# A change to a kernel

A Trainium2 kernel in raw Bass. Each change is traced through the code before it is run; then its result is given, and at the end why.

## The inputs

The reference program's inputs, by name, type and shape:

~~~text
x: float32 [4, 1024, 256]
ctx_768: float32 [4, 64, 192]
L0_xattn_Wq1: float32 [256, 1024]
L0_xattn_Wk1: float32 [256, 1024]
L0_xattn_Wv1: float32 [256, 1024]
L0_xattn_Wo1: float32 [1024, 256]
L0_xattn_bo1: float32 [256]
L0_xattn_Wq2: float32 [256, 1024]
L0_xattn_Wk2: float32 [192, 1024]
L0_xattn_Wv2: float32 [192, 1024]
L0_xattn_Wo2: float32 [1024, 256]
L0_xattn_bo2: float32 [256]
L0_xattn_Wp: float32 [256, 2048]
L0_xattn_bp: float32 [2048]
L0_xattn_W2: float32 [1024, 256]
L0_xattn_b2: float32 [256]
L0_xattn_g1: float32 [256]
L0_xattn_be1: float32 [256]
L0_xattn_g2: float32 [256]
L0_xattn_be2: float32 [256]
L0_xattn_g3: float32 [256]
L0_xattn_be3: float32 [256]
~~~

## The kernel

This version passes the check below. Parts that the changes do not touch are left out, as marked.

~~~python
from collections import namedtuple
from contextlib import ExitStack
import concourse.bass as bass
from concourse import mybir
from concourse.alu_op_type import AluOpType as ALU
F32 = mybir.dt.float32
F32R = mybir.dt.float32r
ACT = mybir.ActivationFunctionType
AX = mybir.AxisListType
PART = 128
BANK = 512
EPS = 1e-5
SEMAPHORES = """
    x_first_loaded x_loaded0 x_loaded1 cols1_loaded cols_loaded ctx_loaded wkv2_loaded0 wkv2_loaded1 wkv2_loaded2 wkv2_loaded3 rests_loaded0 rests_loaded1 rests_loaded2 rests_loaded3 wqk_loaded wv_loaded wq2_loaded wo2_loaded
    wo1_loaded rows_loaded bp_loaded keys2_stored values2_stored keys2_loaded values2_loaded wp_loaded w2_loaded
    xf_loaded0 xf_loaded1 xf_loaded2 xf_loaded3 x1_stored x2_stored y_stored
# ... lines 17 to 25 stand in the diff
class Waits:
    def __init__(self, engine):
        self.engine, self.seen = engine, {}
    def wait_ge(self, semaphore, value):
        if self.seen.get(semaphore.name, 0) < value:
            self.engine.wait_ge(semaphore, value)
            self.seen[semaphore.name] = value
def numbered(keys):
    return {key: i + 1 for i, key in enumerate(keys)}
def block_kernel(nc, x, ctx, Wq1, Wk1, Wv1, Wo1, bo1, Wq2, Wk2, Wv2, Wo2, bo2, Wp, bp, W2, b2,
                 g1, be1, g2, be2, g3, be3, out):
    B, N, DIM = x.shape
    M, CD = ctx.shape[1:]
    INNER = Wq1.shape[1]
    DH = 64
    HEADS = INNER // DH
    HB = HEADS // 2
    HA = HEADS // 4
    SCALE = DH ** -0.5
    FF = W2.shape[0]
    KT = DIM // PART
    PAIRS = HEADS // 2
    TILES = N // PART
    CHUNKS = N // BANK
    TPC = BANK // PART
# ... lines 51 to 57 left out
    PRING = PAIRS + 1
# ... lines 59 to 61 left out
    TERMS = ((0, 0), (0, 1), (1, 0))
    FIRST = ((0, 0),)
    stack = ExitStack()
    with stack:
        def sb(name, shape, dt=F32):
            return stack.enter_context(nc.sbuf_tensor(name, shape, dt))
        def ps(name, shape):
            return stack.enter_context(nc.psum_tensor(name, shape, F32))
        def overlay(*specs):
            with ExitStack() as scope:
                return [scope.enter_context(nc.sbuf_tensor(n, [PART, *shape], dt)) for n, shape, dt in specs]
        ident = sb("ident", [PART, PART])
        eps = sb("eps", [PART, 1])
        fetched = sb("fetched", [PART, B + 2])
        cols = sb("cols", [PART, 6, KT])
        bp_col = sb("bp_col", [PART, 2 * FT])
        rows = sb("rows", [PART, 3, DIM])
# ... lines 79 to 85 stand in the diff
        sd = sb("sd", [PART, NT])
        rs1 = sb("rs1", [PART, TILES])
        rs2 = sb("rs2", [PART, NT])
        rs3 = sb("rs3", [PART, NT])
        negmean = sb("negmean", [PART, TILES])
        nmax = sb("nmax", [PART, 2, TPC, CHUNKS])
        pick = sb("pick", [PART, PART], F32R)
# ... lines 93 to 120 stand in the diff
        _, wo1_last, oT_last_hi, _, oT_last_lo = overlay(
            ("before_vT", [(PRING + TILES) * N], F32), ("wo1_last", [2, PAIRS, DIM], F32R),
            ("oT_last_hi", [PAIRS, PART], F32R), ("acc_between", [N], F32), ("oT_last_lo", [PAIRS, PART], F32R))
        wo1_hi = wv[:, :, :, :].rearrange("p w k n -> p (w k n)")
        _, wo1_in = overlay(
            ("kept_all", [(PRING + TILES) * N + TILES * BANK + (2 * ARING + 5) * BANK + 8 * N + PART
                          + 10 * KT * PART + 3 * KT * BANK], F32), ("wo1_in", [PAIRS, DIM], F32))
        _, wo1_made = overlay(("oT_first", [PRING - 2, N], F32), ("wo1_made", [PAIRS, DIM], F32R))
        (wkv2, wkv2_rest, _, wq2, wq2T, _, keys2, kv2, wo2, ctx_sb, ctxT) = overlay(
# ... lines 130 to 134 left out
            ("oT_last", [N], F32),
# ... lines 136 to 140 left out
        (values2,) = overlay(("values2", [B // 2, PAIRS, 2, DIM], F32))
        QF = 2 * FF // 4
        (wp0, wp1, wp2, wp3, _, crossB, valuesB_lo, turned_lo0, turned_lo1, w2, _, turned_lo2, _, valuesA, valuesA_lo, _,
         crossA, probs0, probs1, probs2, nmax2, lsum2, rsum2, _, turned0, turned1, turned2, valuesB) = overlay(
            *((f"wp{q}", [2, KT, 2, QF // 2], F32R) for q in range(4)),
            ("oT_rest", [N], F32),
# ... lines 147 to 163 left out
        (wp0_in, wp1_in, wp2_in, wp3_in, _, w2_in) = overlay(
            *((f"wp{q}_in", [2, KT, 2, QF // 2], F32) for q in range(4)), ("before_w2", [9 * N], F32),
            ("w2_in", [2, FT, DIM], F32))
# ... lines 167 to 170 left out
        (_, uT0, _, uT1, _, gate, _, u_full) = overlay(
            ("wp_kept", [9 * N], F32),
            ("uT0", [2, FT, BANK], F32R),
            ("w2_kept", [7 * N], F32),
            ("uT1", [2, FT, BANK], F32R),
            ("crossA_kept", [N], F32),
# ... lines 177 to 184 left out
        banks = {"S0a": SC[0][:, 0:BANK], "S0b": SC[0][:, BANK:], "S1a": SC[1][:, 0:BANK],
                 "S1b": SC[1][:, BANK:], "T0": FS[:, 0:BANK], "T1": FS[:, BANK:], "PV": PX[:, 0:BANK], "PJ": PX[:, BANK:]}
# ... lines 187 to 190 left out
        x1_dram = nc.dram_tensor("x_middle1", (B - 1, PART, TILES, DIM), F32, kind="Internal").ap()
        x2_dram = nc.dram_tensor("x_middle2", (NCH // 2, PART, TPC, DIM), F32, kind="Internal").ap()
# ... lines 193 to 204 left out
        rows_of_a, rows_of_v = numbered(ROWS_A), numbered(key for key in TURNS if key not in ROWS_A)
        def full_by_a(key, k):
            return key[0] == 1 and key[1] < CHUNKS or k == 0 and (key not in ROWS_A or key[1] % 2)
        full_a = numbered((key, k) for key in TURNS for k in range(KT) if full_by_a(key, k))
        full_v = numbered((key, k) for key in TURNS for k in range(KT) if not full_by_a(key, k))
        stat_of = numbered(
# ... lines 211 to 214 left out
            + [key for i in range(NT + 3) for key in
               [(3, i - 3)] * (i >= 3) + [(2, TILES * (B - 1) + i)] * (i < TILES)])
        root_of = numbered([(1, 0), (1, B)] + [(1, b) for b in range(1, B)] + [(2, 0), (2, B - 1), (2, B), (3, 0), (3, 1)])
        root2 = {cc: root_of[(2, 0) if ORDER[cc // CHUNKS] < B - 1 else (2, B - 1 + cc % CHUNKS)] for cc in range(NCH)}
        bias_of = numbered([(1, t) for t in range(NT)] + [(2, i) for i in range(NT)])
# ... lines 220 to 225 stand in the diff
        def turned_by(key, k=KT - 1):
            return KT * turn_of[key] + k + 1
        def xf_loads(n):
            return n // 4 + (1 if n % 4 < CHUNKS else 0) - (1 if n >= NCH else 0)
        def weights_of(P):
            c = (P % PAIRS) * PART
            return slice(c, c + PART)
        CTX_BANKS = ("S0a", "S0b", "S1a", "S1b", "PV", "PJ")
        TURN_BANKS = ("T0", "T1", "PV", "PJ")
        WQ2_BANKS = ("PV", "PJ", "S1a", "S1b")
        def fold_banks(n):
            return CTX_BANKS[2 * n % 6], CTX_BANKS[2 * n % 6 + 1]
        PASS_BANKS = (("T0", "T1"), ("PV", "PJ"))
# ... lines 239 to 244 left out
        def slot(C):
            P, c = divmod(C, CHUNKS)
            (b, n), D = divmod(C, BC), C // (4 * CHUNKS)
            jobs, between = [], []
            if n - BC + 4 in range(CHUNKS if b + 1 < B else 1):
                between += [("ln", next_norm(b, n - BC + 4), k) for k in range(KT)]
            if C % (4 * CHUNKS) == 4 * CHUNKS - 1 and D + 1 < GROUPS:
# ... lines 252 to 262 stand in the diff
        def out1_tiles(C):
            b, n = divmod(C, BC)
            return [(b - 1, TPC * (n - 1) + t) for t in range(TPC)] if b and n in (1, 2) else []
        def ring_pieces(b):
            first = PAIRS * b % PRING
            m = min(PAIRS, PRING - first)
            return [(slice(first, first + m), slice(0, m))] + [(slice(0, PAIRS - m), slice(m, PAIRS))] * (m < PAIRS)
# ... lines 270 to 279 left out
        def _(e):
            need = Waits(e)
            free = dict.fromkeys(banks, ((s.const, 0),))
# ... lines 283 to 286 left out
            def turn_half(key, k, bank):
                need.wait_ge(*rows_there(key))
                need.wait_ge(s.const, 3)
# ... lines 290 to 294 left out
                free[bank] = ((s.hT_lo, turned_by(key, k)),)
            def turn_norm(key, through=("T0", "T1")):
                for k, bank in enumerate(through):
                    turn_half(key, k, bank)
            def normed(key):
                need.wait_ge(s.hT_hi, turned_by(key))
                need.wait_ge(s.hT_lo, turned_by(key))
# ... lines 302 to 308 stand in the diff
                        bank = TURN_BANKS[2 * a + k]
                        need.wait_ge(s.ctx_loaded, 16)
                        need.wait_ge(s.const, 3)
                        bank_free(bank)
                        e.transpose(banks[bank][0:rows_k, 0:PART], ctx_sb[:, a, k * PART:k * PART + rows_k],
                                    ident[:, :]).then_inc(s.ctx_turned, 1)
                        free[bank] = ((s.ctx_copied, 2 * a + k + 1),) + (((s.ctx_copied_a, a + 1),) if k else ())
            def context_products(g):
                need.wait_ge(s.ctx_copied, 4)
# ... lines 318 to 324 left out
                need.wait_ge(s.ctx_copied_a, 2)
                need.wait_ge(rests_loaded[g], 32)
                for n in range(4 * g, 4 * g + 4):
                    i, p = CTX_ORDER[n]
                    bank = CTX_BANKS[n % 6]
                    r = slice(n % 2 * CREST, (n % 2 + 1) * CREST)
# ... lines 331 to 333 left out
                    free[bank] = ((s.kv2_a, n + 1),)
# ... lines 335 to 346 left out
            def fold_keys(p):
                need.wait_ge(s.wq2T_in, KT)
                need.wait_ge(s.wq2T_in_v, KT if p >= 4 else 0)
                need.wait_ge(s.kv2_a, ctx_of[0, p])
# ... lines 351 to 357 left out
                for semaphore, bank in zip((s.keys2_v, s.keys2_a), fold_banks(p)):
                    free[bank] = ((semaphore, p + 1),)
            def fold_values(n):
# ... lines 361 to 363 left out
                for o in range(2):
                    p = 2 * half + o
                    need.wait_ge(s.kv2_a, ctx_of[1, p])
# ... lines 367 to 371 left out
                for head, bank in enumerate(fold_banks(n % 2)):
                    free[bank] = ((s.values2_a, 2 * n + head + 1),)
            def project_qk(P, u, bank="PJ"):
                kind, c = (1 if u < 2 else 0), u % 2
# ... lines 376 to 378 left out
                for i, (w, h) in enumerate(TERMS):
                    for k in range(KT):
                        last = e.matmul(banks[bank], wqk[:, P % 2, w, kind, k, :],
# ... lines 382 to 384 left out
                free[bank] = ((s.split_lo, qk_of[P, u]),)
            def project_v(D, jt, bank="PJ"):
# ... lines 387 to 389 left out
                for i, (h, w) in enumerate(TERMS):
                    for k in range(KT):
                        last = e.matmul(banks[bank], hT[:, h, k, jt * PART:(jt + 1) * PART], wv[:, w, k, :],
                                        start=(i == k == 0), stop=(i == 2 and k == KT - 1))
                last.then_inc(s.v_projected, 1)
                free[bank] = ((s.v_copied, TILES * D + jt + 1),)
            def first_score(C, t, half, head):
                P, c = C // CHUNKS, C % CHUNKS
                bank = PASS_BANKS[head][half]
                need.wait_ge(s.split_hi, qk_of[P, 2 + c])
                need.wait_ge(s.split_hi, qk_of[P, half])
# ... lines 401 to 408 stand in the diff
            def score(R, part, head):
# ... lines 410 to 415 stand in the diff
                        need.wait_ge(s.split_lo, qk_of[P, u])
# ... lines 417 to 428 stand in the diff
                D, p = C // (4 * CHUNKS), C // CHUNKS % 4
                need.wait_ge(s.v_copied, TILES * D + jt + 1)
                need.wait_ge(s.exponential, R + 1)
                bank = products_bank(C)
                if jt == 0:
                    bank_free(bank)
                for head in range(2):
                    c0 = p * PART + head * DH
                    last = e.matmul(banks[bank][head * DH:(head + 1) * DH, :], vT[:, v_slot(D, jt), c0:c0 + DH],
                                    pT[:, jt, head, :], start=(jt == 0), stop=(jt == TILES - 1))
                last.then_inc(s.attended, 1)
                if jt == TILES - 1:
                    free[bank] = ((s.oT_written, C + 1),)
# ... lines 442 to 448 left out
            def out1_whole(b, t, bank):
# ... lines 450 to 452 left out
                for p in range(PAIRS):
                    last = e.matmul(banks[bank][:, 0:DIM], oT[:, (PAIRS * b + p) % PRING, t * PART:(t + 1) * PART],
# ... lines 455 to 576 left out
            for p in range(PAIRS):
                if p == 5:
                    turn_half((1, 1), 1, "T1")
# ... lines 580 to 586 left out
            for i in range(TILES):
                project_v(0, i, ("S0a", "S0b", "S1a", "S1b")[i % 4])
            project_qk(0, 3, "PJ")
            project_qk(1, 0, "S1a")
            project_qk(1, 2, "S1b")
            for C in range(NC):
# ... lines 593 to 599 stand in the diff
                        for head in range(2):
                            first_score(*next_part(C + 1, jt), head)
                for jt in range(TILES):
                    attend(TILES * C + jt)
                whole_array(slot(C))
            for i in range(NT + 3):
# ... lines 606 to 619 left out
                elif i < TILES:
# ... lines 621 to 629 left out
                    if f == 5 and c + 1 < NCH:
                        turn_norm((3, c + 1))
                    if c and f % 2 == 1:
                        ffn_down(c - 1, f // 2)
        @block.vector
# ... lines 635 to 642 stand in the diff
            def stats1(b, t):
                if b == 0 and t < TPC:
                    need.wait_ge(s.x_first_loaded, 16)
                else:
                    need.wait_ge(x_loaded[b % 2], 16 * (b // 2 + 1))
                ln_stats(xres[:, b % 2, t, :], mv1[:, t, :], (1, TILES * b + t))
            def ln_inverse(rs, root):
                need.wait_ge(s.ln_root, root_of[root])
                e.reciprocal(rs, sd[:, 0:rs.shape[-1]]).then_inc(s.ln_rstd, 1)
            def negate_means(mv, b):
                need.wait_ge(s.ln_turned, KT * CHUNKS * b)
                e.tensor_scalar(negmean[:, :], mv, -1.0, None, ALU.mult).then_inc(s.ln_negated, 1)
            def ln_rows(key, root, src, mv, rs, slots=range(TPC)):
                need.wait_ge(s.ln_rstd, root)
                need.wait_ge(s.ln_turned, KT * turn_of[key])
                for j in slots:
                    e.tensor_scalar(xn[:, j, :], src(j), mv[:, j, 0:1], rs[:, j:j + 1],
                                    ALU.subtract, ALU.mult).then_inc(s.ln_rows, 1)
            def norm1(i):
                t0 = i * TPC
                ln_rows((1, i), root_of[1, B * i], lambda j: xres[:, 0, t0 + j, :], mv1[:, t0:t0 + TPC], rs1[:, t0:t0 + TPC])
            def norm2(i, slots):
                t0 = TILES * ORDER[i // CHUNKS] + TPC * (i % CHUNKS)
                need.wait_ge(xf_loaded[i % 4], 16 * xf_loads(i))
                ln_rows((2, i), root2[i], lambda j: xf[:, i % 4, j, :], mv2[:, t0:t0 + TPC], rs2[:, t0:t0 + TPC], slots)
            def norm3(i, slots=range(TPC)):
                t0 = TPC * FORDER[i]
                need.wait_ge(xf_loaded[i % 4], 16 * xf_loads(NCH + i))
                ln_rows((3, i), root_of[3, int(t0 >= NT - TILES)], lambda j: xf[:, i % 4, j, :], mv3[:, t0:t0 + TPC],
                        rs3[:, t0:t0 + TPC], slots)
            def turn_half(key, k, bank):
                hi, lo = (hT[:, w, k, key[1] % 2 * BANK:(key[1] % 2 + 1) * BANK] for w in range(2))
                need.wait_ge(s.hT_hi, turned_by(key, k))
                if (key, k) in full_v:
                    need.wait_ge(s.cols_loaded, 64)
                    which = key[0] - 1
                    e.tensor_scalar(banks[bank], banks[bank], cols[:, 2 * which, k:k + 1],
                                    cols[:, 2 * which + 1, k:k + 1], ALU.mult, ALU.add).then_inc(s.hT_full_v, 1)
                    need.wait_ge(s.hT_full_v, full_v[key, k])
                else:
                    need.wait_ge(s.hT_full, full_a[key, k])
                e.tensor_tensor(lo, banks[bank], hi.bitcast(F32), ALU.subtract).then_inc(s.hT_lo, 1)
            def turn_norm(key, through=("T0", "T1")):
                for k, bank in enumerate(through):
                    turn_half(key, k, bank)
            def context_turn():
                bpt = PART // M
                for a in range(2):
                    for k, rows_k in ((0, PART), (1, CREST)):
                        need.wait_ge(s.ctx_turned, 2 * a + k + 1)
                        e.tensor_copy(ctxT[0:rows_k, k, a * bpt:(a + 1) * bpt, :],
                                      banks[TURN_BANKS[2 * a + k]][0:rows_k, 0:PART].rearrange("p (b m) -> p b m", b=bpt)
                                      ).then_inc(s.ctx_copied, 1)
            def fold_keys(p):
                need.wait_ge(s.keys2_product, p + 1)
                need.wait_ge(s.ctx_product, 2 * PAIRS)
                e.tensor_scalar(keys2[:, :, :, p * PART:p * PART + DH],
                                banks[fold_banks(p)[0]].rearrange("p (k b m) -> p b k m", k=KT, b=B), SCALE, None, ALU.mult
                                ).then_inc(s.keys2_v, 1)
            def turn_wq2():
                for k in range(KT):
# ... lines 704 to 716 stand in the diff
                e.tensor_reduce(nmax[:, head, t, half:half + 1], banks[PASS_BANKS[head][half]], AX.X, ALU.max,
                                negate=True).then_inc(s.row_max, 1)
            def gather_max(C):
                need.wait_ge(s.row_max, passed(C, TPC - 1, CHUNKS - 1, 1))
                need.wait_ge(s.max_turned, C)
                need.wait_ge(s.maxima_zeroed, 1)
                e.tensor_reduce(maxima[:, :, 0:TPC], nmax[:, :, :, :], AX.X, ALU.min).then_inc(s.max_in, 1)
            def turn_max(C):
                need.wait_ge(s.max_in, C + 1)
                need.wait_ge(s.const, 8)
                need.wait_ge(s.shift_in, C)
                for head in range(2):
                    for q in range(0, PART, SQUARE):
                        last = e.transpose(maxima_T[head * DH:head * DH + SQUARE, q:q + SQUARE],
                                           maxima[q:q + SQUARE, head, :])
                last.then_inc(s.max_turned, 1)
            def fold_sums(C):
                need.wait_ge(s.probs_added, (TILES - 1) * (C + 1))
                need.wait_ge(s.summed, C)
                e.tensor_reduce(folded[:, :], acc[:, C % ARING].rearrange("p h (b n) -> p (h b) n", n=SQUARE), AX.X, ALU.add,
                                apply_transpose=True).then_inc(s.acc_folded, 1)
            def invert_sums(C, bank):
                need.wait_ge(s.summed, C + 1)
                for head in range(2):
                    r = slice(head * DH, (head + 1) * DH)
# ... lines 742 to 747 left out
            def split_wo1(q):
                hi, lo = (w[:, 2 * q:2 * q + 2, :] for w in (wo1_made, wo1))
                need.wait_ge(s.wo1_made_a, q + 1)
                e.tensor_tensor(lo, wo1_in[:, 2 * q:2 * q + 2, :], hi.bitcast(F32), ALU.subtract).then_inc(s.wo1_lo, 1)
# ... lines 752 to 768 left out
            def split_keys(k, half):
                hi, lo = (keys_hl[0][:, w, k, half * BANK:(half + 1) * BANK] for w in range(2))
# ... lines 771 to 781 left out
            def exponential2(i):
# ... lines 783 to 794 left out
                need.wait_ge(s.shift_in, NC)
                e.tensor_tensor(P3[:, HB:], s3[:, HB:], nm[:, HB:].unsqueeze(2).to_broadcast([PART, HB, M]), ALU.add
                                ).then_inc(s.soft_sub, 1)
            def turn2(i):
# ... lines 799 to 801 left out
                for half in range(2):
                    hi, lo = (part[:, 4 * half:4 * half + 4, :].rearrange("p j n -> p (j n)") for part in turned[i % 3])
                    need.wait_ge(s.p2T_a, 2 * i + half + 1)
                    e.tensor_tensor(lo, banks[f"T{half}"], hi.bitcast(F32), ALU.subtract).then_inc(s.p2T_v, 1)
# ... lines 806 to 813 left out
            def ffn_up(c, f):
# ... lines 815 to 819 left out
                e.scalar_tensor_tensor(u_full[:, i % 3, :], banks[("S0b", "S1b")[f % 2]], bp_col[:, f:f + 1],
                                       gate[:, i % 4, :], ALU.add, ALU.mult).then_inc(s.gated, 1)
# ... lines 822 to 824 left out
                e.tensor_tensor(uT[c % 2][:, 1, f, :], u_full[:, i % 3, :], uT[c % 2][:, 0, f, :].bitcast(F32),
                                ALU.subtract).then_inc(s.u_lo, 1)
# ... lines 827 to 928 left out
        def _(e):
            need = Waits(e)
            def ln_root(var, root, stat):
                need.wait_ge(s.ln_agg, stat_of[stat])
                need.wait_ge(s.const, 4)
                need.wait_ge(s.ln_rstd, root_of[root] - 1)
                e.activation(sd[:, 0:var.shape[-1]], var, ACT.Sqrt, bias=eps[:, 0:1]).then_inc(s.ln_root, 1)
            def norm_rows(key, src, rs, t0):
                need.wait_ge(s.ln_negated, key[1] // CHUNKS if key[0] == 1 else B)
                need.wait_ge(s.ln_rstd, root_of[key[0], key[1] // CHUNKS])
                need.wait_ge(s.ln_turned, KT * turn_of[key])
                n = TPC * (rows_of_a[key] - 1)
                for j in range(TPC):
                    e.activation(xn[:, j, :], src(j), ACT.Identity, bias=negmean[:, t0 + j:t0 + j + 1]
                                 ).then_inc(s.ln_centred, 1)
                for j in range(TPC):
                    need.wait_ge(s.ln_centred, n + j + 1)
                    e.activation(xn[:, j, :], xn[:, j, :], ACT.Copy, scale=rs[:, t0 + j:t0 + j + 1]
                                 ).then_inc(s.ln_rows_a, 1)
# ... lines 948 to 954 left out
            def hT_free(key):
                norm, i = key
                if norm == 1 and i >= CHUNKS:
                    b = i // CHUNKS
                    need.wait_ge(s.qk_projected, qk_of[PAIRS * b - 1, 2 + i % CHUNKS])
                    need.wait_ge(s.v_projected, GROUPS_B * TILES * b)
                elif norm == 2 and i < CHUNKS:
                    need.wait_ge(s.qk_projected, qk_of[PAIRS * B - 1, 2 + i])
# ... lines 963 to 969 left out
            def turn_half(key, k, bank):
# ... lines 971 to 976 left out
                e.activation(hT[:, 0, k, c * BANK:(c + 1) * BANK], banks[bank], ACT.Identity, bias=b, scale=g
                             ).then_inc(s.hT_hi, 1)
                if (key, k) in full_a:
                    need.wait_ge(s.hT_hi, turned_by(key, k))
                    e.activation(banks[bank], banks[bank], ACT.Identity, bias=b, scale=g).then_inc(s.hT_full, 1)
# ... lines 982 to 984 left out
            def context_turn():
                bpt = PART // M
                for a in range(2):
                    need.wait_ge(s.ctx_copied, 2 * a + 2)
                    e.copy(ctxT[CREST:PART, 1, a * bpt:(a + 1) * bpt, :],
                           banks[TURN_BANKS[2 * a + 1]][0:CREST, 0:PART].rearrange("p (b m) -> p b m", b=bpt)
                           ).then_inc(s.ctx_copied_a, 1)
            def context_product(n):
                i, p = CTX_ORDER[n]
                need.wait_ge(s.ctx_product, n + 1)
                e.copy(kv2[:, i, p, :], banks[CTX_BANKS[n % 6]][:, 0:B * M]).then_inc(s.kv2_a, 1)
            def turn_wq2():
                for k in range(KT):
                    need.wait_ge(s.wq2_turned, 2 * k + 1)
                    e.copy(wq2T[:, 0:4, k * PART:(k + 1) * PART],
                           banks[WQ2_BANKS[2 * k]].rearrange("p (j n) -> p j n", j=4)).then_inc(s.wq2T_in, 1)
            def fold_keys(p):
                need.wait_ge(s.keys2_product, p + 1)
                need.wait_ge(s.ctx_product, 2 * PAIRS)
                e.activation(keys2[:, :, :, p * PART + DH:(p + 1) * PART],
                             banks[fold_banks(p)[1]].rearrange("p (k b m) -> p b k m", k=KT, b=B), ACT.Copy, scale=SCALE
                             ).then_inc(s.keys2_a, 1)
            def fold_values(n):
                half, b2 = divmod(n, B // 2)
                need.wait_ge(s.values2_product, n + 1)
                need.wait_ge(s.keys2_product, PAIRS)
                for head, bank in enumerate(fold_banks(n % 2)):
# ... lines 1012 to 1023 stand in the diff
                need.wait_ge(s.values2_product, PAIRS // 2 * (B // 2))
                if D:
                    need.wait_ge(s.attended, (4 * CHUNKS * D - 1) * TILES + jt + 1)
                e.copy(vT[:, v_slot(D, jt), :], banks[bank]).then_inc(s.v_copied, 1)
            def exponential(R):
                jt = R % TILES
                need.wait_ge(s.scored, 2 * R + 2)
# ... lines 1031 to 1034 left out
                e.activation(pT[:, jt].rearrange("p h n -> p (h n)"), SC[R % 2][:, :], ACT.Exp
                             ).then_inc(s.exponential, 1)
            def make_shift(C):
                need.wait_ge(s.max_turned, C + 1)
                need.wait_ge(s.mask_made, 1)
                need.wait_ge(s.scored, 2 * TILES * C)
                for t in range(TPC):
                    last = e.activation(shift[:, t * PART:(t + 1) * PART], maxima_T[:, :], ACT.Copy,
                                        scale=mask[:, t:t + 1])
                last.then_inc(s.shift_in, 1)
            def write_oT(C):
# ... lines 1046 to 1053 left out
                e.copy(oT[:, P % PRING, c * BANK:(c + 1) * BANK], banks[products_bank(C)]).then_inc(s.oT_written, 1)
            def split_wo1(q):
                need.wait_ge(s.wo1_loaded, 16)
                need.wait_ge(s.values2_stored, 16)
                e.copy(wo1_made[:, 2 * q:2 * q + 2, :], wo1_in[:, 2 * q:2 * q + 2, :]).then_inc(s.wo1_made_a, 1)
# ... lines 1059 to 1085 left out
            def split_keys(j, k):
                hi, lo = (keys_hl[j % 2][:, w, k, :] for w in range(2))
                need.wait_ge(s.keys2_loaded, 16 * (j + 1))
                e.copy(hi, lo.bitcast(F32)).then_inc(s.keys2_hi, 1)
            def split_values(j, half):
                hi, lo = (part[:, 4 * half:4 * half + 4, :] for part in values[j % 2])
# ... lines 1092 to 1094 left out
                e.copy(hi, lo.bitcast(F32)).then_inc(s.values2_hi, 1)
            def exponential2(i):
# ... lines 1097 to 1101 left out
                need.wait_ge(s.scored, 2 * ROUNDS)
                need.wait_ge(s.shift_in, NC)
# ... lines 1104 to 1116 left out
            def ffn_up(c, f):
# ... lines 1118 to 1126 left out
                e.copy(uT[c % 2][:, 0, f, :], u_full[:, i % 3, :]).then_inc(s.u_hi, 1)
            def fetch_table(function, n):
                need.wait_ge(s.const, 4)
# ... lines 1130 to 1213 left out
        def _(e):
            need = Waits(e)
            def split_weights(raw, hi, lo, semaphore, n):
                e.tensor_scalar(hi, raw, 1.0, 1.0, ALU.mult, ALU.mult).then_inc(semaphore, 1)
                need.wait_ge(semaphore, 2 * n + 1)
                e.tensor_tensor(lo, raw, hi.bitcast(F32), ALU.subtract).then_inc(semaphore, 1)
# ... lines 1220 to 1249 left out
            def add_probs(R):
                C, jt = R // TILES, R % TILES
                total = acc[:, C % ARING]
                need.wait_ge(s.exponential, R + 1)
                if jt == 1:
                    need.wait_ge(s.acc_folded, C - ARING + 1 if C >= ARING else 0)
                    e.tensor_tensor(total, pT[:, jt - 1], pT[:, jt], ALU.add).then_inc(s.probs_added, 1)
                else:
                    need.wait_ge(s.probs_added, (TILES - 1) * C + jt - 1)
                    e.tensor_tensor(total, total, pT[:, jt], ALU.add).then_inc(s.probs_added, 1)
            def scale_oT(C):
                there = oT[:, C // CHUNKS % PRING, C % CHUNKS * BANK:(C % CHUNKS + 1) * BANK]
                need.wait_ge(s.sum_inverse, C + 1)
                need.wait_ge(s.oT_written, C + 1)
                e.tensor_tensor(there, there, sums[:, C % 2, :], ALU.mult).then_inc(s.oT_scaled, 1)
            def split_oT(C, b, t):
                j = t % TPC
                hi, lo = oT_parts[t % 2]
# ... lines 1268 to 1277 left out
            def split_last(t):
# ... lines 1279 to 1282 left out
                for there, pairs in ring_pieces(b):
                    last = e.tensor_tensor(oT_last_lo[:, pairs, :], oT[:, there, t * PART:(t + 1) * PART],
                                           oT_last_hi[:, pairs, :].bitcast(F32), ALU.subtract)
                last.then_inc(s.oT_lo, 1)
            def scale2(i):
                P3 = probs[i % 3][:, :].rearrange("p (h m) -> p h m", h=HEADS)
                need.wait_ge(s.soft_inverse, i + 1)
                e.tensor_tensor(P3, P3, rsum2[:, i % 2, :].unsqueeze(2).to_broadcast([PART, HEADS, M]), ALU.mult
                                ).then_inc(s.scaled2, 1)
            def split_keys(j, k, half):
                hi, lo = (keys_hl[j % 2][:, w, k, half * BANK:(half + 1) * BANK] for w in range(2))
                need.wait_ge(s.keys2_hi, KT * j + k + 1)
                last = e.tensor_tensor(lo, lo.bitcast(F32), hi.bitcast(F32), ALU.subtract)
                if half:
                    last.then_inc(s.keys2_lo, 1)
            def split_values(j, half):
                hi, lo = (part[:, 4 * half:4 * half + 4, :] for part in values[j % 2])
                need.wait_ge(s.values2_hi, 2 * j + half + 1)
                e.tensor_tensor(lo, lo.bitcast(F32), hi.bitcast(F32), ALU.subtract).then_inc(s.values2_lo, 1)
            def split_ffn(n):
                q, f4 = n // 2, FT // 4
                need.wait_ge(s.wp_loaded, 16 * 8)
                need.wait_ge(s.w2_loaded, 16)
                if n % 2:
                    part = slice(q * f4, (q + 1) * f4)
                    split_weights(w2_in[:, 1, part], w2[:, 0, part], w2[:, 1, part], s.ffn_split, n)
# ... lines 1309 to 1315 stand in the diff
                            pattern=[[-1, PART]], channel_multiplier=1).then_inc(s.const, 1)
            e.memset(eps[:, :], EPS).then_inc(s.const, 1)
            e.memset(maxima_T[:, :], 0.0).then_inc(s.const, 1)
            e.memset(pick[:, :].bitcast(F32), 0.0).then_inc(s.const, 1)
            need.wait_ge(s.const, 6)
            for r in (0, DH):
                e.memset(pick[r:r + TPC, :].bitcast(F32), 1.0).then_inc(s.const, 1)
            need.wait_ge(s.const, 8)
            e.tensor_tensor(mask[:, :], ident[:, 0:TPC], ident[:, DH:DH + TPC], ALU.add).then_inc(s.mask_made, 1)
# ... lines 1325 to 1334 left out
            need.wait_ge(s.const, 8)
# ... lines 1336 to 1341 left out
            for C in range(NC):
                (P, c), (b, n) = divmod(C, CHUNKS), divmod(C, BC)
# ... lines 1344 to 1379 left out
        def _(e):
# ... lines 1381 to 1418 left out
            for i, w in enumerate((Wk2, Wv2)):
                for half in range(2):
                    part = slice(half * INNER // 2, (half + 1) * INNER // 2)
                    rest = slice(half * INNER // 4, (half + 1) * INNER // 4)
                    e.dma_start(wkv2[:, i, part], w[0:PART, part]).then_inc(wkv2_loaded[2 * i + half], 16)
# ... lines 1424 to 1445 left out
            need.wait_ge(s.keys2_a, PAIRS)
            need.wait_ge(s.keys2_v, PAIRS)
            e.dma_start(keys2_dram, keys2[:, :, :, :].rearrange("p b k n -> p b (k n)")).then_inc(s.keys2_stored, 16)
            need.wait_ge(s.values2_a, PAIRS * (B // 2))
            e.dma_start(values2_dram, values2[:, :, :, :, :]).then_inc(s.values2_stored, 16)
            load_x(1)
            for P in range(B * PAIRS):
# ... lines 1453 to 1469 left out
                if P % PAIRS == 1 and b:
# ... lines 1471 to 1473 left out
                    need.wait_ge(s.ln_agg, stat_of[2, TILES * b - 1])
# ... lines 1475 to 1481 left out
            need.wait_ge(s.scored, 2 * ROUNDS - 4 * TILES)
            load_keys2(0)
            need.wait_ge(s.scored, 2 * ROUNDS)
            need.wait_ge(s.shift_in, NC)
# ... lines 1486 to 1500 left out
            for i in range(NCH // 2):
# ... lines 1502 to 1510 left out
                need.wait_ge(s.ln_agg, stat_of[3, TPC * (i + 1) - 1])
                load_x1(i + NCH // 2)
            for i in range(NCH):
                b, t0 = ORDER[FORDER[i] // CHUNKS], FORDER[i] % CHUNKS * TPC
                pieces = [slice(0, TPC)] if i + 1 < NCH else [slice(j, j + 1) for j in range(TPC)]
                for part in pieces:
                    need.wait_ge(s.y_added, TPC * i + part.stop)
                    e.dma_start(out[b, (t0 + part.start) * PART:(t0 + part.stop) * PART, :].rearrange(
                        "(t p) d -> p t d", p=PART), xf[:, i % 4, part]).then_inc(s.y_stored, 16)
# ... lines 1520 to 1545 left out
~~~

## The check

Each version is built for the chip and then run in the instruction-level simulator with its race detector on. The run must end, and the outputs must be finite and agree with the reference within bounds. A version can fail by a data race, a semaphore race, a deadlock, NaN or inf, wrong values, a read of memory that it has not written, or a refusal by the build. The simulator fills memory that was never written with NaN and refuses most reads of bytes that still belong to an earlier tile. The race detector takes semaphore waits and drains, with what follows from them, as order. Queue order serves between TensorE's matmuls and transposes, except in the row-tile case below; on another engine it does not order a compute instruction's write after an earlier compute instruction's read, whatever the distance. It also counts as data races, when nothing orders them, two engines on one PSUM bank and 32-partition quadrant, reads included; two matmuls from different row tiles of one tiling mode into one bank and quadrant; and two Pool instructions in which different Q7 cores both read or both write the same 16 partitions, the cores being counted from each operand's start partition. A wait on an engine's compute instruction covers its earlier compute instructions. Most reads of SBUF or PSUM bytes last written under another tensor's name are refused, padding included.

## Change 1, to the kernel above

~~~diff
--- before.py
+++ after.py
@@ -17,9 +17,9 @@
     const mask_made quads_made maxima_zeroed wqk_split wv_split ffn_split probs_added bias_added bias3_added scaled2 keys2_lo
     ctx_turned ctx_product wq2_turned keys2_product values2_product ln_turned qk_projected v_projected first_scored0 first_scored1
     scored attended acc_folded summed out1_product scored2 turned2 out2_product up_product down_product
-    ctx_copied wq2T_in_v keys2_v ln_stats ln_agg ln_rstd ln_rows ln_negated hT_full_v hT_lo split_lo row_max max_in max_turned
+    ctx_copied wq2T_in_v keys2_v ln_stats ln_agg ln_rstd ln_rows ln_negated hT_full_v hT_lo keys_changed split_lo row_max max_in max_turned
     sum_inverted sum_inverse oT_scaled oT_hi oT_lo wo1_made_a wo1_lo wo1_stored wo1_lo_stored wo1_hi wo1_again wo1_last x1_added x2_added soft_max soft_sub soft_sum soft_inverse p2T_v gated u_lo y_added
-    ln_root ln_centred ln_rows_a hT_hi hT_full ctx_copied_a kv2_a wq2T_in keys2_a values2_a split_hi v_copied shift_in exponential oT_written
+    ln_root ln_centred ln_rows_a hT_hi hT_full ctx_copied_a kv2_a wq2T_in keys2_a values2_a keys_rounded keys_copied split_hi v_copied shift_in exponential oT_written
     keys2_hi keys2_lo_v exp2_first exp2 p2T_a gelu u_hi values2_hi values2_lo
 """
 Semaphores = namedtuple("Semaphores", SEMAPHORES.split())
@@ -79,7 +79,7 @@
         xres = sb("xres", [PART, 2, TILES, DIM])
         hT = sb("hT", [PART, 2, KT, N], F32R)
         xn = sb("xn", [PART, TPC, DIM])
-        stats = sb("stats", [PART, TILES, 6])
+        stats = sb("stats", [PART, TPC, 6])
         mv1 = sb("mv1", [PART, TILES, 2])
         mv2 = sb("mv2", [PART, NT, 2])
         mv3 = sb("mv3", [PART, NT, 2])
@@ -93,28 +93,34 @@
         mask = sb("mask", [PART, TPC])
         SQUARE = 32
         maxima = sb("maxima", [PART, 2, SQUARE])
-        ones = sb("ones", [PART, DH])
+        keys_full = sb("keys_full", [PART, BANK // 2])
         QB = BANK // SQUARE
         quads = sb("quads", [PART, PART])
         folded = sb("folded", [PART, 2 * QB])
         rsum = sb("rsum", [PART, QB])
-        (oT, pT, vT, acc, _, qk1, sums, qk0, shift, maxima_T, raw_qk, wqk, raw_v, wv, wo1) = overlay(
+        (oT, pT, vT, acc, shift, qk1, sums, qk0, maxima_T, raw_qk, wqk, raw_v, wv, wo1) = overlay(
             ("oT", [PRING, N], F32),
             ("pT", [TILES, 2, BANK], F32),
             ("vT", [TILES, BANK], F32),
             ("acc", [ARING, 2, BANK], F32),
-            ("acc_rest_kept", [2, BANK], F32),
-            ("qk1", [4, N], F32R),
+            ("shift", [BANK], F32R),
+            ("qk1", [4 * N + BANK], F32R),
             ("sums", [2, BANK], F32),
-            ("qk0", [4, N], F32R),
-            ("shift", [BANK], F32R),
+            ("qk0", [4 * N + BANK], F32R),
             ("maxima_T", [PART], F32),
             ("raw_qk", [2, KT, PART], F32),
             ("wqk", [2, 2, 2, KT, PART], F32R),
             ("raw_v", [KT, BANK], F32),
             ("wv", [2, KT, BANK], F32R),
             ("wo1", [PAIRS, DIM], F32R))
-        qk = (qk0, qk1)
+        PAIR = BANK // 2
+        queries1 = [tile[:, 0:2 * N].rearrange("p (w n) -> p w n", w=2) for tile in (qk0, qk1)]
+        keys_lo = [tile[:, 2 * N:3 * N].rearrange("p (c n) -> p c n", c=CHUNKS) for tile in (qk0, qk1)]
+        keys_hi = [tile[:, 3 * N:].rearrange("p (c n) -> p c n", c=CHUNKS) for tile in (qk0, qk1)]
+        def key_part(P, w, r, jt):
+            c, t = divmod(jt, TPC)
+            start = t * PART if w else (t + 2) % TPC * PART
+            return (keys_lo if w else keys_hi)[P % 2][r, c, start:start + PART]
         _, *places = overlay(("oT_kept", [PRING, N], F32),
                              *((f"oT_part{n}", [PAIRS, PART], F32R) for n in range(4)))
         oT_parts = (places[0:2], places[2:4])
@@ -220,6 +226,7 @@
         CTX_ORDER = [(i, TPC * half + p) for i in range(2) for half in range(PAIRS // TPC) for p in (0, 2, 1, 3)]
         ctx_of = numbered(CTX_ORDER)
         qk_of = numbered((P, u) for P in range(B * PAIRS) for u in (0, 2, 1, 3))
+        keys_of = numbered((P, u) for P in range(B * PAIRS) for u in range(CHUNKS))
         def rows_there(key):
             return ((s.ln_rows_a, TPC * rows_of_a[key]) if key in rows_of_a
                     else (s.ln_rows, TPC * rows_of_v[key]))
@@ -252,11 +259,11 @@
                 between += [("v", D + 1, jt) for jt in range(TILES)]
             through = ("PV", "T0") if between and between[0][0] == "ln" else ("PV", "S0b", "S1a")
             if 1 <= C < NC - 1:
-                jobs += [("sum", C - 1, "T1")]
+                jobs += [("sum", C - 1, "S1b")]
             jobs += [(*job, through[i % len(through)]) for i, job in enumerate(between)]
             after = P + 1 + c
             if after < B * PAIRS:
-                jobs += [("qk", after, 1 - c, "S1b")]
+                jobs += [("qk", after, 1 - c, "T1")]
             if after < B * PAIRS:
                 jobs += [("qk", after, 3 - c, "PJ")]
             return jobs + [("out1", *tile, through[i % len(through)]) for i, tile in enumerate(out1_tiles(C))]
@@ -302,7 +309,7 @@
             def rouse(n):
                 need.wait_ge(s.const, 1)
                 for _ in range(n):
-                    e.matmul(banks["S1b"][0:DH, 0:DH], ones[:, :], ones[:, :], start=True, stop=True)
+                    e.matmul(banks["S1b"][0:DH, 0:DH], sums[:, 0, 0:DH], sums[:, 0, 0:DH], start=True, stop=True)
             def context_turn():
                 for a in range(2):
                     for k, rows_k in ((0, PART), (1, CREST)):
@@ -401,8 +408,7 @@
                 bank_free(bank)
                 q0, r = c * BANK + t * PART, slice(head * DH, (head + 1) * DH)
                 for m, (w, h) in enumerate(FIRST):
-                    last = e.matmul(banks[bank], qk[P % 2][r, w, q0:q0 + PART],
-                                    qk[P % 2][r, 2 + h, half * BANK:(half + 1) * BANK],
+                    last = e.matmul(banks[bank], queries1[P % 2][r, w, q0:q0 + PART], keys_hi[P % 2][r, half, PAIR:],
                                     start=(m == 0), stop=(m == len(FIRST) - 1))
                 last.then_inc(first_scored[head], 1)
                 free[bank] = ((s.row_max, passed(C, t, half, head)),)
@@ -410,6 +416,7 @@
                 C, jt = R // TILES, R % TILES
                 P, c = C // CHUNKS, C % CHUNKS
                 bank, r = SC[R % 2][:, head * BANK:(head + 1) * BANK], slice(head * DH, (head + 1) * DH)
+                fresh = jt % TPC < 2
                 if part < len(TERMS):
                     for u in (2 + c, jt // TPC):
                         need.wait_ge(s.split_hi, qk_of[P, u])
@@ -417,12 +424,15 @@
                     if part == 0:
                         bank_free(f"S{R % 2}" + "ab"[head])
                     h, w = TERMS[part]
-                    queries, keys = slice(c * BANK, (c + 1) * BANK), slice(jt * PART, (jt + 1) * PART)
-                    e.matmul(bank, qk[P % 2][r, 2 + h, keys], qk[P % 2][r, w, queries], start=(part == 0), stop=False)
-                else:
+                    last = e.matmul(bank, key_part(P, h, r, jt), queries1[P % 2][r, w, c * BANK:(c + 1) * BANK],
+                                    start=(fresh and part == 0), stop=(not fresh and part == len(TERMS) - 1),
+                                    skip_group_check=not fresh)
+                elif fresh:
                     need.wait_ge(s.shift_in, C + 1)
                     need.wait_ge(s.const, 8)
-                    e.matmul(bank, pick[r, :], shift[r, :], start=False, stop=True).then_inc(s.scored, 1)
+                    last = e.matmul(bank, pick[r, :], shift[r, :], start=False, stop=True)
+                if part == len(TERMS) - (0 if fresh else 1):
+                    last.then_inc(s.scored, 1)
                     free[f"S{R % 2}" + "ab"[head]] = ((s.exponential, R + 1),)
             def attend(R):
                 C, jt = R // TILES, R % TILES
@@ -593,7 +603,7 @@
                 for jt in range(TILES):
                     if C == NC - 1 and jt == TILES - 2:
                         sum_quads(C - 1, "T0")
-                    for part in range(len(TERMS) + 1):
+                    for part in range(len(TERMS) + (jt % TPC < 2)):
                         for head in range(2):
                             score(TILES * C + jt, part, head)
                     if C + 1 < NC:
@@ -635,8 +645,8 @@
         def _(e):
             need = Waits(e)
             def ln_stats(src, mv_of, key):
-                n, slot = stat_of[key], key[1] % TILES
-                need.wait_ge(s.ln_agg, n - TILES if n > TILES else 0)
+                n, slot = stat_of[key], stat_of[key] % TPC
+                need.wait_ge(s.ln_agg, n - TPC if n > TPC else 0)
                 e.bn_stats(stats[:, slot, :], src).then_inc(s.ln_stats, 1)
                 need.wait_ge(s.ln_stats, n)
                 e.bn_aggr(mv_of, stats[:, slot, :]).then_inc(s.ln_agg, 1)
@@ -704,13 +714,25 @@
                     need.wait_ge(s.wq2_turned, 2 * k + 2)
                     e.tensor_copy(wq2T[:, 4:8, k * PART:(k + 1) * PART],
                                   banks[WQ2_BANKS[2 * k + 1]].rearrange("p (j n) -> p j n", j=4)).then_inc(s.wq2T_in_v, 1)
+            def change_keys(P, u, bank):
+                n, later = keys_of[P, u], banks[bank][:, PAIR:]
+                need.wait_ge(s.keys_rounded, n)
+                need.wait_ge(s.keys_copied, n)
+                e.tensor_tensor(keys_lo[P % 2][:, u, 0:PAIR], banks[bank][:, 0:PAIR],
+                                keys_hi[P % 2][:, u, PAIR:2 * PAIR].bitcast(F32), ALU.subtract)
+                e.tensor_tensor(later, later, keys_full[:, :], ALU.subtract).then_inc(s.keys_changed, 1)
+                need.wait_ge(s.keys_changed, n)
+                need.wait_ge(s.split_hi, qk_of[P, u])
+                e.tensor_tensor(keys_lo[P % 2][:, u, PAIR:], later, keys_hi[P % 2][:, u, 0:PAIR].bitcast(F32),
+                                ALU.subtract).then_inc(s.split_lo, 1)
+            def split_queries(P, u, bank):
+                span = slice((u - 2) * BANK, (u - 1) * BANK)
+                need.wait_ge(s.split_hi, qk_of[P, u])
+                hi, lo = (queries1[P % 2][:, w, span] for w in range(2))
+                e.scalar_tensor_tensor(lo, banks[bank], SCALE, hi.bitcast(F32), ALU.mult, ALU.subtract
+                                       ).then_inc(s.split_lo, 1)
             def split_qk(P, u, bank="PJ"):
-                kind, c = (1 if u < 2 else 0), u % 2
-                span = slice(c * BANK, (c + 1) * BANK)
-                need.wait_ge(s.split_hi, qk_of[P, u])
-                hi, lo = (qk[P % 2][:, 2 * kind + w, span] for w in range(2))
-                e.scalar_tensor_tensor(lo, banks[bank], SCALE if kind == 0 else 1.0, hi.bitcast(F32),
-                                       ALU.mult, ALU.subtract).then_inc(s.split_lo, 1)
+                (change_keys if u < 2 else split_queries)(P, u, bank)
             def row_max(C, t, half, head):
                 need.wait_ge(first_scored[head], TILES * C + CHUNKS * t + half + 1)
                 need.wait_ge(s.max_in, C)
@@ -1012,12 +1034,18 @@
                     e.copy(values2[:, b2, 2 * half:2 * half + 2, head, :],
                            banks[bank].rearrange("p (o n) -> p o n", o=2)).then_inc(s.values2_a, 1)
             def split_qk(P, u, bank="PJ"):
-                kind, c = (1 if u < 2 else 0), u % 2
                 need.wait_ge(s.qk_projected, qk_of[P, u])
                 if P >= 2:
                     need.wait_ge(s.scored, 4 * TILES * (P - 1))
-                e.activation(qk[P % 2][:, 2 * kind, c * BANK:(c + 1) * BANK], banks[bank], ACT.Copy,
-                             scale=SCALE if kind == 0 else 1.0).then_inc(s.split_hi, 1)
+                if u >= 2:
+                    e.activation(queries1[P % 2][:, 0, (u - 2) * BANK:(u - 1) * BANK], banks[bank], ACT.Copy, scale=SCALE
+                                 ).then_inc(s.split_hi, 1)
+                    return
+                need.wait_ge(s.keys_changed, keys_of[P, u] - 1)
+                e.copy(keys_full[:, :], banks[bank][:, 0:PAIR]).then_inc(s.keys_copied, 1)
+                e.copy(keys_hi[P % 2][:, u, PAIR:], banks[bank]).then_inc(s.keys_rounded, 1)
+                need.wait_ge(s.keys_changed, keys_of[P, u])
+                e.copy(keys_hi[P % 2][:, u, 0:PAIR], banks[bank][:, PAIR:]).then_inc(s.split_hi, 1)
             def copy_v(D, jt, bank="PJ"):
                 n = TILES * D + jt
                 need.wait_ge(s.v_projected, n + 1)
@@ -1309,7 +1337,7 @@
                 else:
                     split_weights(wp_in[q][:, 1], wp[q][:, 0], wp[q][:, 1], s.ffn_split, n)
             FFN_SPLITS = [i for i in range(TILES + 6, NT) if i % TILES in (6, 7, 0)]
-            e.memset(ones[:, :], 1.0).then_inc(s.const, 1)
+            e.memset(sums[:, 0, 0:DH], 1.0).then_inc(s.const, 1)
             e.memset(ident[:, :], 0.0).then_inc(s.const, 1)
             need.wait_ge(s.const, 2)
             e.affine_select(out=ident[:, :], in_=ident[:, :], compare_op=ALU.not_equal, fill=1.0, base=0,
~~~

### Trace

1. The hunks in order.
- Semaphores `keys_changed`, `keys_rounded`, `keys_copied` are added.
- `stats` shrinks to `TPC` slots.
- `ones` gives way to `keys_full`. `shift` moves into the old `acc_rest_kept`, and `qk0`/`qk1` grow by `BANK`. New views `queries1`, `keys_lo`, `keys_hi`, `key_part`.
- `keys_of` numbers the key projections.
- `slot`: the sum job moves to S1b, the key projection to T1.
- `rouse` reads `sums[:, 0, 0:DH]`.
- `first_score` reads the new views.
- `score`: non-fresh tiles accumulate with no `start` and no shift matmul.
- The part loop runs 4 or 3 times.
- `ln_stats` uses a ring of `TPC`.
- VectorE: `change_keys`, `split_queries`.
- ScalarE: `split_qk` makes three copies for keys.
- Pool memsets `sums` in place of `ones`.

2. Sizes and layout. The code implies N=1024, CHUNKS=2, TILES=8, TPC=4, PAIRS=8, PRING=9, DIM=256. `kept_all` counts `(2 * ARING + 5) * BANK + 8 * N` past `vT`. The old layout gives acc, 2 kept, 2 sums and 1 shift bank. The new one gives acc, 1 shift, 2 sums and 2 extra, so 5 again, and `wo1_in` keeps its place. With ARING=2, which the `oT_last` overlay fits: acc 21N–23N, `shift` 23N–23.5N, `qk1` 23.5N–28N, `sums` 28N as before, `qk0` 29N–33.5N. Outside the overlay the change is +1024 −256 −96 = +672 bytes per partition; the total cannot be formed.

3. Who else lives at 23N–24N? `oT_last_lo` starts at 17N + 4N + N + N = 23N. It now covers `shift` and the chunk-0 hi queries of `qk1`. P=31 is odd and uses `qk1`.
- `shift` is last read at jt=5 of C=NC−1, since jt 6 and 7 are not fresh.
- Chunk-0 queries are last read in C=NC−2; C=NC−1 reads hi columns 512:1024, at 24N–24.5N.
- `split_last` reads `oT` of the last pair. For chunk 0, `scale_oT(NC-2)` waits on `sum_inverse`, and `invert_sums` waits on `s.summed, C + 1`. That product comes from `sum_quads(C - 1, "T0")`, issued at jt=6, after the jt=5 shift matmul.
- A wait on a TensorE instruction covers its earlier ones, so this chain orders both last reads. The waits of `split_last` itself are left out.

The sizes of the context overlay are left out too. The first new writes there, `split_qk(1, 2)` and `make_shift(0)`, follow `qk_projected` and `max_turned`. These come from TensorE work that follows the context loop printed before `project_qk(1, 2, "S1b")`.

4. The views. `tile[:, 3 * N:]` has 1536 columns, 768 per chunk. `keys_hi[:, u, PAIR:]` is 512 wide, matching the bank. Columns 0:256 receive hi(K2−K0, K3−K1). `key_part` with w=0 starts at 256, 384, 0, 128 for t=0..3: hi K0, hi K1 and the two differences. With w=1 it starts at 0, 128, 256, 384, where `change_keys` writes lo K0, lo K1 and the lo differences. `first_score` reads `[r, half, PAIR:]`, all four true hi tiles. The indices agree.

5. Does the accumulation survive? R=0 and R=2 both use `SC[0]`, R=1 and R=3 `SC[1]`; jt 4 and 5 start again. The Trainium skill, "PSUM — Partial Sum Buffer", states that a matmul without `first_mm` adds where the bit is set. It also states that `last_mm` and ScalarE accesses leave the bits alone, and warns that another `first_mm` in the bank clears them. Between jt and jt+2 TensorE touches the other `SC` tensor, `PASS_BANKS` (T0, T1, PV, PJ), and T0 for the last sum. Slot jobs on S0b, S1a and S1b come after the jt loop, and the next uses are fresh jt 0 and 1. `exponential` writes `pT` and only reads `SC`. The sum is q·K0 + shift + q·(K2−K0), which is right to fp32 rounding. `bank_free` at part 0 waits on `s.exponential` of R−2 before the add. Each bank keeps one row tile `r`. Whether the builder accepts `skip_group_check`, the Trainium skill does not say.

6. `scored` counts. A fresh tile increments at part 3 and a non-fresh one at part 2, once per head, so `2 * R + 2` holds. `last` is bound in both branches. The `shift_in` wait dropped for non-fresh tiles guards nothing they read. `make_shift` waits for `2 * TILES * C`, past the last shift read of C−1.

7. The key bank between ScalarE and VectorE, for n=`keys_of[P, u]`.
- ScalarE waits for `qk_projected` and `keys_changed` n−1, then makes two copies. For n=1 the wait value is 0 and is skipped; otherwise it frees `keys_full`.
- VectorE waits for `keys_rounded` n and `keys_copied` n before it reads or writes the bank.
- Its first two ops touch disjoint columns, and `keys_changed` on the second covers the first.
- ScalarE's third copy waits for `keys_changed` n.
- VectorE's third op waits for `keys_changed` n (its own write) and `split_hi` (the third copy).
- TensorE reuses the bank on `split_lo`.

The two engines never share the bank unordered. Each `tensor_tensor` has one PSUM input, and the PSUM output is fp32, both legal.

8. Overwrite of `keys_lo` and `keys_hi`. ScalarE waits for `s.scored, 4 * TILES * (P - 1)`, and VectorE inherits that through `keys_copied`. For P=2 the value is 32, all scores of P=0. `score` waits on `split_hi` and `split_lo`, which cover the earlier copy and the earlier lo write.

9. Order of `keys_of`. Slot (P, c=0) issues (P+1, 1) and slot (P, c=1) issues (P+2, 0), giving (1,0), (1,1), (2,0), (2,1), the numbered order. Each (P, u) still increments `split_hi` and `split_lo` once. ScalarE now blocks until VectorE reaches `change_keys`. That would hang only if VectorE needed later ScalarE work first. The programs of both engines are left out, and the printed lines show no such cycle.

10. Swapped banks. `project_qk` sets `free["T1"]` to `split_lo`, and `first_score` calls `bank_free(bank)`. T1's prior entry is `row_max`, and S1b's is `exponential`. T0 in `through` is a separate bank. The `bank_free` calls of `project_qk` and `sum_quads` are left out.

11. `rouse`. Pool's memset writes `sums[:, 0, 0:DH]` under that name as `const` increment 1, and `rouse` waits for `s.const, 1`. Later writes of `sums` follow `summed`, a later TensorE increment. No printed line still names `ones`.

12. `stats` ring. n=1..4 use slots 1, 2, 3, 0, and n=5 reuses slot 1 after `ln_agg` ≥ 1. In general slot n % 4 was last read by aggregate n−4, the value waited for.

13. Weighing. No printed line shows a fault. The riskiest new access is ScalarE's third copy against VectorE on the key bank, closed by `need.wait_ge(s.keys_changed, keys_of[P, u])` and `need.wait_ge(s.split_hi, qk_of[P, u])`. Next is the sharing of 23N–24N, closed through `summed`. The residual risks are a cycle from the new ScalarE wait, a refusal over space or the new flag, and an unseen overlay access. The version is expected to pass.

Verdict before the run: it passes the check (chance of passing: 72 in 100).

### Result

The version passed the check.

## Why change 1 passed

A near version failed with a data race:

~~~text
PsumBankConflict: PSUM bank conflict (core 0): Activation READ(score0) and the earlier DVE READ(score0) both use PSUM bank 0, partitions 0-31, and nothing orders them: the earlier instruction is DVE instruction #46 and engine Activation is only synchronized with DVE instructions through #45.
Prior Instruction I-13606 : DVE TensorTensor out=[dt.float32r@qk0_set+2048:[[4608, 128], [1, 256]]] in=[dt.float32@score0_set:[[1024, 128], [1, 256]], dt.float32@qk0_set+3328:[[4608, 128], [1, 256]]] op=AluOpType.subtract 
[cut]
~~~

From that version to this one:

~~~diff
--- before.py
+++ after.py
@@ -719,7 +719,7 @@
                 need.wait_ge(s.keys_rounded, n)
                 need.wait_ge(s.keys_copied, n)
-                e.tensor_tensor(later, later, keys_full[:, :], ALU.subtract).then_inc(s.keys_changed, 1)
                 e.tensor_tensor(keys_lo[P % 2][:, u, 0:PAIR], banks[bank][:, 0:PAIR],
                                 keys_hi[P % 2][:, u, PAIR:2 * PAIR].bitcast(F32), ALU.subtract)
+                e.tensor_tensor(later, later, keys_full[:, :], ALU.subtract).then_inc(s.keys_changed, 1)
                 need.wait_ge(s.keys_changed, n)
                 need.wait_ge(s.split_hi, qk_of[P, u])
~~~

The change was most exposed at the key projection's PSUM bank, which ScalarE and VectorE use in turns. ScalarE's third copy reads `banks[bank][:, PAIR:]` after `need.wait_ge(s.keys_changed, keys_of[P, u])`, so every VectorE access of that bank issued so far must be covered by `keys_changed`.

The check's rule is that a wait on a compute instruction covers it and that engine's earlier compute instructions. Here the increment sits on `e.tensor_tensor(later, later, keys_full[:, :], ALU.subtract)`, issued after the `keys_lo[P % 2][:, u, 0:PAIR]` subtraction, so it covers both.

The near version issued them the other way round. Its message names that `keys_lo` subtraction: output `qk0_set+2048` is 2N, the start of `keys_lo`, and input `qk0_set+3328` is 3N + 256, `keys_hi[..., PAIR:2 * PAIR]` for u=0. It is DVE instruction #46, while Activation is synchronized only through #45, likely the `keys_changed` instruction. The Activation read is likely the third copy.

Both accesses are reads, of columns 0:256 and likely 256:512. The Trainium skill, "PSUM — Partial Sum Buffer", agrees with the message: two engines on one bank and quadrant collide even as readers of disjoint columns, and can read wrong data.

VectorE's last subtraction waits on `s.split_hi`, which orders it after the third copy. Behaviour on a chip: not run.

The trace in hindsight. Step 7 decided it: "`keys_changed` on the second covers the first" is the order that the near version lacked, and step 13 named this pair as the riskiest.

The message confirms step 2's N=1024, with a `qk0` row of 4608 = 4N + 512; it does not show the other sizes. Step 2's ARING=2 and step 3's P=31 were inferred. Steps 3, 9, 10 and 11 rested partly on left-out lines: the waits of `split_last`, the engine programs, the `bank_free` calls and the writes of `sums`.

The pass settles, for the build and the simulator, the doubts over space, `skip_group_check`, a cycle from the new ScalarE wait, and the overlays.

To carry over. When a change hands one PSUM bank back and forth between ScalarE and VectorE, check that the increment each side waits on covers the other engine's last access to that bank so far, counting reads and disjoint columns.
